# A change to a kernel

A Trainium2 kernel in raw Bass. Each change is traced through the code before it is run; then its result is given, and at the end why.

## The reference

~~~python
import numpy as np
import jax
import jax.numpy as jnp
def _softmax(x, axis=-1):
    return jax.nn.softmax(x, axis=axis)
def _gelu(x):
    return jax.nn.gelu(x, approximate=True)
def _silu(x):
    return jax.nn.silu(x)
def _sigmoid(x):
    return jax.nn.sigmoid(x)
def _layernorm(x, axis=-1, eps=1e-05):
    m = jnp.mean(x, axis=axis, keepdims=True)
    v = jnp.var(x, axis=axis, keepdims=True)
    return (x - m) / jnp.sqrt(v + eps)
def _scatter_add(tgt, idx, src, axis=0):
    return tgt.at[idx].add(src)
def _segment_sum(src, seg, n):
    return jax.ops.segment_sum(src, seg, n)
kernel_name = 'mk_adj_ffn_d1_adj_r2_2ec9cd'
def setup_inputs(seed: int=0):
    np.random.seed(seed)
    _w = jnp.asarray
    def _rec_inputs():
        import jax
        import jax.numpy as jnp
        _gk = jax.random.key(seed)
        x = -0.0005207 + 1.001 * jax.random.normal(jax.random.fold_in(_gk, 1), (4096, 128), jnp.float32)
        _w = (1.0 + jnp.arange(4096, dtype=jnp.float32)) ** (-0.5)
        _w = _w / _w.mean()
        _pij = jnp.clip(0.000976562 * _w[:, None] * _w[None, :], 0.0, 1.0)
        _a = jax.random.uniform(jax.random.fold_in(_gk, 2), (4096, 4096)) < _pij
        adj = _a.astype(jnp.int32)
        return (x, adj)
    x, adj = _rec_inputs()
    def _L0_gnn_setup():
        import jax, jax.numpy as jnp
        import numpy as np
        N, D, H = (4096, 128, 128)
        NEG_BIG = -1000000000.0
        LEAKY_SLOPE = 0.01
        key = jax.random.key(seed)
        ks = jax.random.split(key, 6)
        inlayer = jax.random.normal(ks[0], (N, D), jnp.float32)
        inlayer2 = jax.random.normal(ks[1], (N, D), jnp.float32)
        adj_mat = jax.random.randint(ks[2], (N, N), 0, 2, jnp.int32)
        W = jax.random.uniform(ks[3], (H, D), jnp.float32, -1.0, 1.0) * np.float32(np.sqrt(6.0 / (D + H)))
        b = jnp.zeros((H,), jnp.float32)
        w1 = jax.random.uniform(ks[4], (H,), jnp.float32, -1.0, 1.0) * np.float32(np.sqrt(6.0 / (H + 1)))
        b1 = jnp.zeros((1,), jnp.float32)
        w2 = jax.random.uniform(ks[5], (H,), jnp.float32, -1.0, 1.0) * np.float32(np.sqrt(6.0 / (H + 1)))
        b2 = jnp.zeros((1,), jnp.float32)
        return {'inlayer': inlayer, 'inlayer2': inlayer2, 'adj_mat': adj_mat, 'W': W, 'b': b, 'w1': w1, 'b1': b1, 'w2': w2, 'b2': b2}
    _L0_gnn_all = _L0_gnn_setup()
    _L0_gnn_in = {k: v for k, v in _L0_gnn_all.items() if k in ('inlayer2', 'W', 'b', 'w1', 'b1', 'w2', 'b2')}
    del _L0_gnn_all
    def _L0_ffn_setup():
        import jax, jax.numpy as jnp
        import numpy as np
        B, T, D, H, E = (16, 2048, 128, 256, 8)
        key = jax.random.key(seed)
        ks = jax.random.split(key, 5)
        x = jax.random.normal(ks[0], (B, T, D), dtype=jnp.float32)
        gate_w = jax.random.normal(ks[1], (D, E), dtype=jnp.float32) * 0.02
        gate_b = jnp.zeros((E,), dtype=jnp.float32)
        W1 = jax.random.normal(ks[2], (E, D, H), dtype=jnp.float32) * 0.02
        b1 = jnp.zeros((E, H), dtype=jnp.float32)
        W2 = jax.random.normal(ks[3], (E, H, D), dtype=jnp.float32) * 0.02
        b2 = jnp.zeros((E, D), dtype=jnp.float32)
        return {'x': x, 'gate_w': gate_w, 'gate_b': gate_b, 'W1': W1, 'b1': b1, 'W2': W2, 'b2': b2}
    _L0_ffn_all = _L0_ffn_setup()
    _L0_ffn_in = {k: v for k, v in _L0_ffn_all.items() if k in ('gate_w', 'gate_b', 'W1', 'b1', 'W2', 'b2')}
    del _L0_ffn_all
    return {'x': x, 'adj': adj, 'L0_gnn_inlayer2': _L0_gnn_in['inlayer2'], 'L0_gnn_W': _L0_gnn_in['W'], 'L0_gnn_b': _L0_gnn_in['b'], 'L0_gnn_w1': _L0_gnn_in['w1'], 'L0_gnn_b1': _L0_gnn_in['b1'], 'L0_gnn_w2': _L0_gnn_in['w2'], 'L0_gnn_b2': _L0_gnn_in['b2'], 'L0_ffn_gate_w': _L0_ffn_in['gate_w'], 'L0_ffn_gate_b': _L0_ffn_in['gate_b'], 'L0_ffn_W1': _L0_ffn_in['W1'], 'L0_ffn_b1': _L0_ffn_in['b1'], 'L0_ffn_W2': _L0_ffn_in['W2'], 'L0_ffn_b2': _L0_ffn_in['b2']}
def reference(x, adj, L0_gnn_inlayer2, L0_gnn_W, L0_gnn_b, L0_gnn_w1, L0_gnn_b1, L0_gnn_w2, L0_gnn_b2, L0_ffn_gate_w, L0_ffn_gate_b, L0_ffn_W1, L0_ffn_b1, L0_ffn_W2, L0_ffn_b2):
    import jax
    import jax.numpy as jnp
    def _L0_gnn_ref(inlayer, inlayer2, adj_mat, W, b, w1, b1, w2, b2):
        import jax, jax.numpy as jnp
        import numpy as np
        N, D, H = (4096, 128, 128)
        NEG_BIG = -1000000000.0
        LEAKY_SLOPE = 0.01
        h = inlayer2 @ W.T + b
        f1 = h @ w1 + b1
        f2 = h @ w2 + b2
        logits = f1[:, None] + f2[None, :]
        bias_mat = NEG_BIG * (1.0 - (adj_mat > 0).astype(jnp.float32))
        coefs = jax.nn.softmax(jax.nn.leaky_relu(logits, LEAKY_SLOPE) + bias_mat, axis=-1)
        vals = coefs @ inlayer
        return vals
    def _L0_ffn_ref(x, gate_w, gate_b, W1, b1, W2, b2):
        import jax, jax.numpy as jnp
        import numpy as np
        B, T, D, H, E = (16, 2048, 128, 256, 8)
        Bb, Tt, Dd = x.shape
        Ee = gate_w.shape[1]
        xf = x.reshape(-1, Dd)
        N = xf.shape[0]
        logits = xf @ gate_w + gate_b
        probs = jax.nn.softmax(logits, axis=-1)
        top2_vals, top2_idx = jax.lax.top_k(probs, 2)
        cw = jnp.zeros((N, Ee), dtype=xf.dtype).at[jnp.arange(N)[:, None], top2_idx].add(top2_vals)
        def step(acc, params):
            w1, bb1, w2, bb2, we = params
            h = jax.nn.gelu(xf @ w1 + bb1, approximate=False)
            y = h @ w2 + bb2
            return (acc + we[:, None] * y, None)
        out, _ = jax.lax.scan(step, jnp.zeros_like(xf), (W1, b1, W2, b2, cw.T))
        return out.reshape(Bb, Tt, Dd)
    x = x + _L0_gnn_ref(_layernorm(x, axis=-1), L0_gnn_inlayer2, adj, L0_gnn_W, L0_gnn_b, L0_gnn_w1, L0_gnn_b1, L0_gnn_w2, L0_gnn_b2)
    x = x + _L0_ffn_ref(_layernorm(x, axis=-1)[None], L0_ffn_gate_w, L0_ffn_gate_b, L0_ffn_W1, L0_ffn_b1, L0_ffn_W2, L0_ffn_b2)[0]
    return x
_drawn_inputs = setup_inputs
def setup_inputs(seed=0):
    import zlib
    import numpy as np
    out = dict(_drawn_inputs(seed))
    spreads = {'L0_gnn_b': (0.0, 0.1),
     'L0_ffn_gate_b': (0.0, 0.585),
     'L0_ffn_b1': (0.0, 0.8),
     'L0_ffn_b2': (0.0, 0.436)}
    factors = {'L0_ffn_gate_w': 3.314, 'L0_ffn_W1': 7.767, 'L0_ffn_W2': 7.089}
    for name, (base, spread) in spreads.items():
        noise = np.random.default_rng([zlib.crc32(name.encode()), seed]).standard_normal(out[name].shape)
        drawn = base * np.exp(spread * noise) if base else spread * noise
        out[name] = jnp.asarray(drawn.astype(out[name].dtype))
    for name, factor in factors.items():
        out[name] = (out[name] * factor).astype(out[name].dtype)
    return out
~~~

## The kernel

This version passes the check below. Parts that the changes do not touch are left out, as marked.

~~~python
from contextlib import ExitStack
import concourse.bass as bass
from concourse import mybir
P = 128
ALU = mybir.AluOpType
ACT = mybir.ActivationFunctionType
F32 = mybir.dt.float32
F16 = mybir.dt.float16
U8 = mybir.dt.uint8
U32 = mybir.dt.uint32
I32 = mybir.dt.int32
AX_X = mybir.AxisListType.X
RMAX = bass.bass_isa.ReduceOp.max
SLOPE = 0.01
STEEP = 1.0 - SLOPE
LN_EPS = 1e-5
X_SCALE = 1024.0
# ... lines 18 to 23 stand in the diff
    E, _, H = W1.shape
    NK = N // P
    ST = 512
    NS = N // ST
    TS = ST // P
    Q = 4
    QJ = N // Q
    NB = QJ // P
    PR = 128
    NP = ST // PR
# ... lines 34 to 36 left out
    CR = 5
    FC = H // P
    LAG = 2
    RW = D + 4
# ... lines 41 to 49 left out
    GROUP = ((0, CH * TS), (CH * TS, HEAD * TS), (HEAD * TS, HEAD * TS + TS), (HEAD * TS + TS, NK))
    NT = (2 * HEAD * ST + E * (TW - 1)) // TW
    STEPS_D = [(s, e) for s in range(HEAD, NS) for e in range(E)]
    ND = len(STEPS_D)
    NT1 = CH * ST * 2 // TW + E - 1
# ... lines 55 to 58 left out
    with ExitStack() as ctx:
        def sb(name, shape, dt=F32):
            return ctx.enter_context(nc.sbuf_tensor(name, shape, dt))
        def sem(name):
            return ctx.enter_context(nc.semaphore(name))
        bank = ctx.enter_context(nc.psum_tensor("bank", [P, 8, 512], F32))
        maskT = sb("maskT", [P, 2, ST // 32, NB, 32, 4], U8)
        mask = sb("mask", [P, SLOTS, PS_, QJ], U8)
        g_row = sb("g_row", [P, N])
        Y = sb("Y", [P, NK, D])
        x2 = sb("x2", [P, NK, D])
        share1 = sb("share1", [P, N])
        rows = sb("rows", [P, NK, RW])
        share3 = sb("share3", [P, N])
        c = sb("c", [P, CR, ST])
# ... lines 74 to 79 stand in the diff
        x_j = share3[:, :].rearrange("p (k d) -> p k d", d=D)
        w1raw = share3[:, 0:E * H].rearrange("p (e f) -> p e f", e=E)
        w2raw = share3[:, E * H:2 * E * H].rearrange("p (c d) -> p c d", d=D)
        ones = sb("ones", [P, P])
        ident = sb("ident", [P, P])
        ident16 = sb("ident16", [P, P], F16)
# ... lines 86 to 92 left out
        f1_col = sb("f1_col", [P, NK])
        f2_col = sb("f2_col", [P, NK])
        nf2 = sb("nf2", [P, NK])
        part_max = sb("part_max", [P, 3])
        all_max = sb("all_max", [P, 3])
        tmp = sb("tmp", [P, 8])
        bias_g = sb("bias_g", [P, 1])
        bias_r = sb("bias_r", [P, 1])
        bias_u = sb("bias_u", [P, 1])
# ... lines 102 to 104 left out
        gate_hl = sb("gate_hl", [P, 2 * E], F16)
        lgl = sb("lgl", [P, TS, E])
        r_col = sb("r_col", [P, NK])
        u_col = sb("u_col", [P, NK])
        ru = sb("ru", [P, NK])
        nmru = sb("nmru", [P, NK])
        nmrs = sb("nmrs", [P, NK])
        st1 = sb("st1", [P, NK, 6])
        mv1 = sb("mv1", [P, NK, 2])
        sd1 = sb("sd1", [P, NK])
        rs1 = sb("rs1", [P, NK])
        all_rows = sb("all_rows", [P, D])
        oT = sb("oT", [P, ST])
        empty = sb("empty", [P, ST], F16)
        steep_e = sb("steep_e", [P, 1])
        all_h = sb("all_h", [P, D + 1], F16)
        all_l = sb("all_l", [P, D + 1], F16)
        rinv = sb("rinv", [P, TS])
        st2 = sb("st2", [P, TS, 6])
        mv2 = sb("mv2", [P, TS, 2])
        sd2 = sb("sd2", [P, TS])
        warm = sb("warm", [P, 1])
        rs2 = sb("rs2", [P, TS])
# ... lines 128 to 133 stand in the diff
        b1_sb = sb("b1_sb", [E * FC, P])
        b1T = sb("b1T", [P, E * FC])
        b2hl = sb("b2hl", [2, E * D], F16)
        upper = sb("upper", [2, 1])
        lower = sb("lower", [2, 1])
        ones16 = sb("ones16", [P, P], F16)
        scale16 = sb("scale16", [2, P], F16)
        before32 = sb("before32", [P, P])
        before16 = sb("before16", [P, P], F16)
# ... lines 143 to 147 left out
        at = [0]
        def carve(words):
            at[0] += words
            return hid[:, at[0] - words:at[0]]
        xt = carve(XR * TP * RW).rearrange("p (r s w) -> p r s w", r=XR, s=TP)
        xt16 = xt.bitcast(F16)
        xt_id = xt.bitcast(I32)
        xtT = carve(2 * TW).bitcast(F16).rearrange("p (r v t) -> p r v t", r=2, v=2)
        hd = carve(GR * FC * ST).rearrange("p (r f t) -> p r f t", r=GR, f=FC)
        hw = HR * FC * TW // 2
        h = g_row[:, 0:2 * FC * TW].rearrange("p (r f t) -> p r f t", r=2, f=FC)
        hh, hl = (g_row[:, 2 * FC * TW + v * hw:2 * FC * TW + (v + 1) * hw].bitcast(F16).rearrange(
            "p (r f t) -> p r f t", r=HR, f=FC) for v in range(2))
        y_sb = Y[:].rearrange("p k d -> p (k d)")[:, 0:YR * TP * D].rearrange("p (r s d) -> p r s d", r=YR, s=TP)
# ... lines 162 to 231 left out
        bias_ready = sem("bias_ready")
        f1row_ready = sem("f1row_ready")
        grow_ready = sem("grow_ready")
        ru_exp = sem("ru_exp")
        mv1_ready = sem("mv1_ready")
        sd1_ready = sem("sd1_ready")
        nmrs_ready = sem("nmrs_ready")
        rs1_ready = sem("rs1_ready")
# ... lines 240 to 246 stand in the diff
        whi_made = sem("whi_made")
        b1_ready = sem("b1_ready")
        b1_copied = sem("b1_copied")
        dve_step = sem("dve_step")
        turned = sem("turned")
        c_ready = sem("c_ready")
        c_used = sem("c_used")
# ... lines 254 to 302 left out
        def need(eng, s, v):
            if not (isinstance(v, int) and v <= 0):
                eng.wait_ge(s, v)
        def by_chunk(t):
            return t.rearrange("(q b a e) d -> q a b e d", q=Q, b=NB, a=32, e=4)
        dst_k = lambda t, q: t[32 * q:32 * q + 32].rearrange("a (b e) d -> a b (e d)", e=4)
        by_k = lambda t: t.rearrange("(p k) d -> p k d", p=P)
        adj_v = adj.rearrange("(t s i) (q j) -> t q i s j", s=ST // 32, i=32, q=Q)
        out_v = out.rearrange("(n t p) d -> n p t d", t=TS, p=P)
        sums = bank[:, 5:8:2, :].rearrange("p b (t c) -> p b t c", c=256)
        ROWS = (1, 2, 5, 6, 7, 4)
        AHEAD = 8
# ... lines 315 to 323 left out
        def _(sp):
            half = NK // 2
            sp.dma_start(W_sb[:], gnn_w).then_inc(small_in, 16)
            for v, src in enumerate((gnn_w1, gnn_w2)):
                sp.dma_start(w_col[:, v:v + 1], src.rearrange("(p a) -> p a", a=1)).then_inc(small_in, 16)
            for n in range(2):
                part = slice(n * half, (n + 1) * half)
                sp.dma_start(in2_j[:, part], by_k(in2)[:, part]).then_inc(in2_in[n], 16)
# ... lines 332 to 338 stand in the diff
            sp.dma_start(w2raw, W2.rearrange("e (c f) d -> f (e c) d", c=FC)).then_inc(w_in, 16)
            sp.dma_start(b2_raw, b2.rearrange("(a e) d -> a (e d)", a=1)).then_inc(b2_in, 16)
            sp.wait_ge(b2_lo, 1)
            sp.dma_start(b2hl[1:2], b2_low).then_inc(b2_split, 16)
            sp.wait_ge(fill_made, 1)
            sorted_p = sorted_x.rearrange("(n p) w -> p n w", p=P)
            for n0 in range(0, NT * TP, YR * TP):
                n1 = min(n0 + YR * TP, NT * TP)
                sp.dma_start(sorted_p[:, n0:n1], fill[:, 0:n1 - n0]).then_inc(filled, 16)
            def store_dense(s):
                sp.wait_ge(dadded, (s - HEAD + 1) * E)
                sp.dma_start(out_v[s], x2[:, s * TS:s * TS + TS, :]).then_inc(out_done, 16)
            for t in range(NT):
                if t == 0:
                    for s_in in sorted_in:
                        sp.wait_ge(s_in, 16 * HEAD * TS)
                    sp.wait_ge(turned, NS * NP)
                if t >= XR:
                    sp.wait_ge(y_out[(t - XR) % YR], 16 * TP * ((t - XR) // YR + 1))
                sp.dma_start(xt[:, t % XR].rearrange("p s w -> p (s w)"),
                             sorted_x[TW * t:TW * t + TW].rearrange("(p s) w -> p (s w)", s=TP)).then_inc(xt_in[t % XR], 16)
            choice_v = choice_y[0:2 * N].rearrange("(v n t p) d -> n v p t d", v=2, t=TS, p=P)
            for t1, s0, s1 in ((NT1, 0, CH), (NT, CH, HEAD)):
                for t in range(t1 - YR, t1):
                    sp.wait_ge(y_out[t % YR], 16 * TP * (t // YR + 1))
                for s in range(s0, s1):
                    for v in range(2):
                        sp.dma_start(yin[s][:, v], choice_v[s, v]).then_inc(yin_in[s], 16)
            store_dense(HEAD)
            for s in range(HEAD // 2):
                sp.wait_ge(out_added, s + 1)
                sp.dma_start(out_v[s], x2[:, s * TS:s * TS + TS, :]).then_inc(out_done, 16)
            store_dense(HEAD + 1)
            for s in range(HEAD // 2, HEAD):
                sp.wait_ge(late_out, s - HEAD // 2 + 1)
                sp.dma_start(out_v[s], x2[:, s * TS:s * TS + TS, :]).then_inc(out_done, 16)
            sp.wait_ge(out_done, 16 * NS)
        @block.gpsimd
        def _(pool):
            pool.memset(lower[:], 1.0).then_inc(pool_step, 1)
            pool.memset(ident[:], 0.0).then_inc(pool_step, 1)
# ... lines 380 to 383 left out
            pool.affine_select(out=ident[:], in_=ident[:], compare_op=ALU.not_equal, fill=1.0, base=0,
                               pattern=[[-1, P]], channel_multiplier=1).then_inc(pool_step, 1)
            pool.wait_ge(pool_step, 3)
            pool.tensor_copy(ident16[:], ident[:])
# ... lines 388 to 394 stand in the diff
            pool.affine_select(out=lower[:], in_=lower[:], compare_op=ALU.is_ge, fill=0.0, base=-1,
                               pattern=[[0, 1]], channel_multiplier=1).then_inc(pool_step, 1)
            pool.wait_ge(pool_step, 5)
            pool.tensor_scalar(upper[:], lower[:], -1.0, 1.0, ALU.mult, ALU.add).then_inc(pool_step, 1)
            def load_adj(s, par):
                need(pool, turned, (s - 1) * NP)
                for q in range(Q):
                    pool.dma_start(mask[32 * q:32 * q + 32, par * NP:par * NP + NP].rearrange("a p s j -> a (p s) j"),
                                   adj_v[s, q]).then_inc(adj_in[par], 16)
            for n in range(2):
                part = slice(n * NB // 2, (n + 1) * NB // 2)
                for q in range(Q):
                    pool.dma_start(dst_k(x_j, q)[:, part],
                                   by_chunk(x)[q].rearrange("a b e d -> a b (e d)")[:, part]).then_inc(xj_in[n], 16)
# ... lines 409 to 416 left out
            def split(raw, hi, lo, done):
# ... lines 418 to 420 left out
                pool.tensor_copy(hi, raw).then_inc(w_step, 1)
                pool.wait_ge(w_step, 2 * n + 2)
                pool.tensor_tensor(lo, raw, hi, ALU.subtract).then_inc(done, 1)
# ... lines 424 to 430 left out
            pool.memset(rows[:, :, D + 1:RW], 0.0)
# ... lines 432 to 434 left out
            pool.affine_select(out=earlier[:], in_=earlier[:], compare_op=ALU.is_ge, fill=0.0, base=-1,
                               pattern=[[1, E], [-1, E]], channel_multiplier=0)
            pool.iota(row_id, [[P, NK]], base=0, channel_multiplier=1)
            pool.iota(tile_i[:], [[1, NT]], base=0, channel_multiplier=0).then_inc(pool_step, 1)
# ... lines 439 to 444 stand in the diff
                                        in_=rows[:, n], in_offset=None).then_inc(sorted_in[v], 16)
            def second_ids(r):
                n0, n1 = GROUP[r]
                pool.wait_ge(sorted_in[0], 16 * n1)
                pool.tensor_scalar(row_id[:, n0:n1], row_id[:, n0:n1], float(N), None, ALU.add)
# ... lines 450 to 480 left out
            pool.tensor_copy(x2[:, (NS - 1) * TS:NS * TS, :], xs[:]).then_inc(x2_kept, 1)
            for t in range(NT):
                place_choice(t)
            for s in range(HEAD // 2):
                part = slice(s * TS, s * TS + TS)
                pool.wait_ge(yin_in[s], 32)
                pool.tensor_tensor(yin[s][:, 0], yin[s][:, 0], yin[s][:, 1], ALU.add).then_inc(first_added, 1)
                pool.wait_ge(first_added, s + 1)
                pool.tensor_tensor(x2[:, part], x2[:, part], yin[s][:, 0], ALU.add).then_inc(out_added, 1)
        @block.scalar
        def _(act):
# ... lines 492 to 502 left out
            in2T_t = in2T.rearrange("d (b e q a1 a0) -> d a0 e q b a1", a0=8, e=4, q=Q, b=NB)
            for b in range(NB):
                act.wait_ge(in2t_ready, b + 1)
                act.activation(in2T_t[:, b], bank[:, TURN[b % 4], :].rearrange("p (e q b a) -> p e q b a", e=4, q=Q, b=NB),
                               ACT.Copy).then_inc(in2t_act, 1)
            act.wait_ge(b1_ready, 1)
            act.activation(b1T[:], bank[:, 3, 0:E * FC], ACT.Copy).then_inc(b1_copied, 1)
            act.wait_ge(mv1_ready, 1)
            act.activation(sd1[:], mv1[:, :, 1], ACT.Sqrt, bias=eps[:]).then_inc(sd1_ready, 1)
            def normed(k0, k1):
                for k in range(k0, k1):
                    act.activation(xin[:, k], x_j[:, k], ACT.Identity, bias=nmrs[:, k:k + 1],
                                   scale=rs1[:, k:k + 1]).then_inc(xin_made, 1)
            act.wait_ge(nmrs_ready, 1)
            normed(0, NK // 2)
            act.wait_ge(bias_ready, 1)
            act.activation(r_col[:], f2_col[:], ACT.Exp, bias=bias_r[:], scale=-STEEP).then_inc(ru_exp, 1)
# ... lines 520 to 527 stand in the diff
                act.wait_ge(c_used, s * NK + NK)
                act.activation(oT[:], bank[:, par, :], ACT.Copy).then_inc(oT_copied, 1)
                need(act, n_ready, s)
                act.activation(empty[:], bank[:, par, :], ACT.Relu, bias=ident[:, D - 1:D], scale=steep_e[:]).then_inc(empty_ready, 1)
            def post_b(s):
                act.wait_ge(xs_ready, s + 1)
                act.activation(x2[:, bass.ds(s * TS, TS), :], xs[:], ACT.Copy).then_inc(x2_kept, 1)
            def post_std(s):
                act.wait_ge(mv2_ready, s + 1)
                act.activation(sd2[:], mv2[:, :, 1], ACT.Sqrt, bias=eps2[:], scale=X_SCALE ** -2).then_inc(sd2_ready, 1)
            def post_c(s):
                if s < NS - 1:
                    act.wait_ge(x2_kept, s + 1)
                need(act, xld_ready, s)
                act.wait_ge(nmr_ready, s + 1)
                for t in range(TS):
                    ins = act.activation(xn2[:, t], xs[:, t], ACT.Identity, bias=nmr[:, t:t + 1], scale=rs2[:, t:t + 1])
                ins.then_inc(xn2_ready, 1)
                act.wait_ge(xn2_ready, s + 1)
                act.activation(rows16[:, s * TS:s * TS + TS, 0:D], xn2[:], ACT.Copy).then_inc(xtok_ready, 1)
            def post_d(s):
# ... lines 549 to 553 left out
                act.activation(xT_of(s).rearrange("p v t -> p (v t)"), bank[:, 5, :].bitcast(F16), ACT.Copy).then_inc(xtc_ready, 1)
# ... lines 555 to 558 left out
            def gelu_dense(j):
                e = STEPS_D[j][1]
                for f in range(FC):
                    act.wait_ge(dh_ready, FC * j + f + 1)
                    need(act, dlow_done, j + 1 - GR)
                    act.activation(hd[:, j % GR, f], bank[:, HD[ITEMS.index(("dense", j)) % 2][f], :], ACT.Gelu,
                                   bias=b1T[:, FC * e + f:FC * e + f + 1], scale=1.0 / (X_SCALE * W_SCALE)).then_inc(dgelu_done, 1)
            def high_dense(j):
                act.wait_ge(dgelu_done, FC * (j + 1))
                need(act, d2_done, j + 1 - HRD)
                act.activation(hdh[:, j % HRD], hd[:, j % GR], ACT.Copy, scale=C_SCALE).then_inc(dhigh_done, 1)
            def supertile(s, first=False, last=False):
                par = s % 2
# ... lines 572 to 579 stand in the diff
                        post_a(s - 1, 1 - par)
                    if p == 2 and not first:
                        post_b(s - 1)
                    if p == 3 and not first:
                        post_std(s - 1)
                    if p == 4 and not first:
                        post_c(s - 1)
                    if p == 5 and not first:
                        post_d(s - 1)
                    if p == 6 and s == NS - 1:
                        act.wait_ge(turned, NS * NP)
                        act.wait_ge(c_ready, s * NK)
# ... lines 592 to 594 left out
                        route_exp(2)
                    if p == 1 and s == 2:
                        act.wait_ge(w_in, 32)
                        act.activation(w1h[:], w1raw, ACT.Copy, scale=W_SCALE).then_inc(whi_made, 1)
# ... lines 599 to 605 stand in the diff
            for s in range(1, NS):
                supertile(s)
            post_a(NS - 1, 1)
            experts = []
            def copy_x(t):
                act.wait_ge(turned_x, t + 1)
                need(act, h_ready, t - 1)
                act.activation(xtT[:, t % 2].rearrange("p v t -> p (v t)"), bank[:, TX, 0:TW].bitcast(F16),
                               ACT.Copy).then_inc(xtT_ready, 1)
            def gelu(t):
                act.wait_ge(h_ready, t + 1)
                need(act, hl_done, t - 1)
                for f in range(FC):
                    ins = act.activation(h[:, t % 2, f], bank[:, HB[(FIRST + t) % 2], TW * f:TW * f + TW], ACT.Gelu,
                                         bias=b1T[:, bass.ds(experts[t] * FC + f, 1)], scale=1.0 / (X_SCALE * W_SCALE))
# ... lines 621 to 646 left out
        def _(dve):
            steps = [0, 0]
            def link(ins):
                steps[0] += 1
                ins.then_inc(dve_step, 1)
                dve.wait_ge(dve_step, steps[0])
# ... lines 653 to 660 left out
            dve.tensor_copy(G12[:], bank[:, 4, 0:4]).then_inc(g_copied, 1)
# ... lines 662 to 664 left out
            at = maskT[:].rearrange("p r s b i e -> p r s b e i")
            at32v = maskT[:].rearrange("p r s b i e -> p r s (b i e)").bitcast(U32)
            mask32 = mask[:].rearrange("p r s j -> p r (s j)").bitcast(U32)
            def turn(n, p, par):
                if isinstance(n, int) and n == 0:
                    dve.wait_ge(adj_part[par * NP + p], 64)
                else:
                    dve.wait_ge(adj_in[par], 64 * n)
                dve.transpose(at32v[:, par, PS_ * p:PS_ * p + PS_, :].rearrange("p s w -> p (s w)"),
                              mask32[:, par * NP + p]).then_inc(turned, 1)
            def stats(k0, k1):
                for k in range(k0, k1):
                    ins = dve.bn_stats(st1[:, k], x_j[:, k])
# ... lines 678 to 681 left out
            link(last)
            for k in range(NK):
                ins = dve.bn_aggr(mv1[:, k], st1[:, k])
# ... lines 685 to 688 left out
            dve.scalar_tensor_tensor(nmrs[:], mv1[:, :, 0], -1.0, rs1[:], ALU.mult, ALU.mult).then_inc(nmrs_ready, 1)
# ... lines 690 to 692 left out
            f12 = bank[:, 4, 32:32 + 2 * NK].rearrange("p (k v) -> p v k", v=2)
            dve.tensor_copy(f1_col[:], f12[:, 0])
            dve.tensor_copy(f2_col[:], f12[:, 1])
            link(dve.tensor_scalar(nf2[:], f12[:, 1], -1.0, None, ALU.mult))
# ... lines 697 to 700 left out
            F1, F2, NF2 = all_max[:, 0:1], all_max[:, 1:2], all_max[:, 2:3]
            tt = lambda o, a, b, op: dve.tensor_tensor(o, a, b, op)
            link(tt(tmp[:, 0:1], c12[:, 0:1], c12[:, 1:2], ALU.add))
            tt(tmp[:, 1:2], tmp[:, 0:1], F2, ALU.add)
# ... lines 705 to 724 stand in the diff
                dve.wait_ge(n_ready, s + 1)
                if s < NS - 1:
                    ins = dve.reciprocal(rinv[:].rearrange("p (b t) -> p b t", b=2), sums[:, :, :, D])
                else:
# ... lines 729 to 731 left out
            def post_sum(s):
                dve.wait_ge(rinv_ready, s + 1)
                for t in range(TS):
                    own = x2[:, s * TS + t] if isinstance(s, int) else x2[:, bass.ds(s * TS + t, 1), :].squeeze(1)
                    ins = dve.scalar_tensor_tensor(xs[:, t], sums[:, t // 2, t % 2, 0:D], rinv[:, t:t + 1],
                                                   own, ALU.mult, ALU.add)
                ins.then_inc(xs_ready, 1)
            def post_b(s, n):
                if n == 0:
                    dve.wait_ge(xs_ready, s + 1)
                    for t in range(TS):
                        ins = dve.bn_stats(st2[:, t], xs[:, t])
# ... lines 744 to 753 left out
            def post_c(s):
                part = slice(s * TS, s * TS + TS)
                dve.wait_ge(xtok_ready, s + 1)
                dve.tensor_tensor(rows16[:, part, D:2 * D], xn2[:], rows16[:, part, 0:D], ALU.subtract).then_inc(xld_ready, 1)
            def post_d(s):
                halves = bank[:, 7, 0:2 * TS * E].rearrange("p (t v e) -> p t v e", v=2, e=E)
                dve.wait_ge(lgp_ready, s + 1)
                dve.scalar_tensor_tensor(lgl[:], halves[:, :, 1], 1.0 / (X_SCALE * W_SCALE),
                                         gateb_sb[:].unsqueeze(1).to_broadcast([P, TS, E]),
                                         ALU.mult, ALU.add).then_inc(post_step, 1)
                dve.wait_ge(post_step, s * POST + POST)
                dve.scalar_tensor_tensor(lg[:, s * TS:s * TS + TS, :], halves[:, :, 0], 1.0 / (X_SCALE * W_SCALE),
                                         lgl[:], ALU.mult, ALU.add).then_inc(lg_kept, 1)
            def route_a(r):
# ... lines 768 to 771 left out
                tt(L, L, rowv[:, 0, n0:n1].unsqueeze(2).to_broadcast([P, n1 - n0, E]), ALU.subtract).then_inc(lgd_ready, 1)
            def route_b(r):
# ... lines 774 to 817 left out
                tt(sel16[:, n0:n1, :], s1, s2, ALU.add).then_inc(sel_ready, 1)
# ... lines 819 to 880 left out
                dve.tensor_scalar(slot_i[:, :, n0:n1], slot[:, :, n0:n1], 0.0, None,
                                  ALU.add).then_inc(slot_ready, 1)
# ... lines 883 to 891 left out
                dve.tensor_reduce(tile_e, past, AX_X, ALU.add)
                done = mark(dve.tensor_reduce(tile_e2, past2, AX_X, ALU.add))
                yield
                dve.wait_ge(dve_step, done)
                done = mark(dve.scalar_tensor_tensor(tile_e, past[:, :, E - 1], -float(E), tile_e, ALU.mult, ALU.add))
                yield
                dve.wait_ge(dve_step, done)
                done = mark(tt(tile_e, tile_e, tile_e2, ALU.add))
# ... lines 900 to 905 left out
            routers = [route_b(r) for r in range(4)]
            def supertile(s, first=False, last=False):
                par = s % 2
                for k in range(NK):
# ... lines 910 to 923 stand in the diff
                    if k in turns and not last:
                        turn((s + 1) // 2, turns.index(k), 1 - par)
                    if not first and k == 8:
                        post_a(s - 1)
                    if not first and k == 10:
                        dve.wait_ge(xn_in, 16)
                        need(dve, x2_kept, s - 1)
                        post_sum(s - 1)
                    if not first and k in BN:
                        post_b(s - 1, BN.index(k))
                    if not first and k == 23:
                        post_c(s - 1)
                    if not first and k == 30:
                        post_d(s - 1)
                    if s == 2 and 16 <= k < 24:
                        v, q = (k - 16) // 4, k % 4
                        if v == 0:
                            raw, hi, lo = (w.rearrange("p a b -> p (a b)")[:, 512 * q:512 * q + 512] for w in (w1raw, w1h[:], w1l[:]))
                        else:
                            raw, hi, lo = (w[:, 4 * q:4 * q + 4] for w in (w2raw, w2hl[:, :, 0, :], w2hl[:, :, 1, :]))
                        dve.wait_ge(whi_made, v + 1)
                        ins = dve.scalar_tensor_tensor(lo, raw, W_SCALE, hi, ALU.mult, ALU.subtract)
                        if k % 4 == 3:
                            ins.then_inc(wsplit, 1)
                    if s == 2 and k == 26:
                        dve.wait_ge(b2_hi, 1)
                        dve.wait_ge(wsplit, 2)
                        dve.scalar_tensor_tensor(b2_low, b2_raw, W_SCALE, b2hl[0:1], ALU.mult, ALU.subtract).then_inc(b2_lo, 1)
# ... lines 952 to 961 left out
            def mean_rows():
# ... lines 963 to 967 left out
                dve.tensor_tensor(all_l[:, 0:D], all_rows[:], all_h[:, 0:D], ALU.subtract).then_inc(all_ready, 1)
# ... lines 969 to 974 left out
            def low(t):
                dve.wait_ge(hh_done, t + 1)
                dve.scalar_tensor_tensor(hl[:, t % HR], h[:, t % 2], C_SCALE, hh[:, t % HR], ALU.mult,
                                         ALU.subtract).then_inc(hl_done, 1)
# ... lines 979 to 985 left out
            def low_dense(j):
                dve.wait_ge(dhigh_done, j + 1)
                dve.scalar_tensor_tensor(hdl[:, j % HRD], hd[:, j % GR], C_SCALE, hdh[:, j % HRD], ALU.mult,
                                         ALU.subtract).then_inc(dlow_done, 1)
            def add_dense(j):
# ... lines 991 to 996 left out
                for i in range(TS):
                    n = s * TS + i
                    ins = dve.scalar_tensor_tensor(x2[:, n], bank[:, YB[ITEMS.index(("dense", j)) % 2], D * i:D * i + D],
# ... lines 1000 to 1044 left out
            for s in range(HEAD // 2, HEAD):
                part = slice(s * TS, s * TS + TS)
                dve.wait_ge(yin_in[s], 32)
                dve.tensor_tensor(x2[:, part], x2[:, part], yin[s][:, 0], ALU.add).then_inc(late_added, 1)
                dve.wait_ge(late_added, s - HEAD // 2 + 1)
                dve.tensor_tensor(x2[:, part], x2[:, part], yin[s][:, 1], ALU.add).then_inc(late_out, 1)
        @block.tensor
        def _(pe):
            mm = pe.matmul
            pe.wait_ge(brep_done, 1)
            mm(bank[:, 4, 0:2], W_sb[:], w_col[:], start=True, stop=True)
            mm(bank[:, 4, 2:4], b_rep, w_col[:], start=True, stop=True).then_inc(gc_done, 1)
            pe.wait_ge(pool_const, 1)
            def turn_in2(b):
                pe.wait_ge(in2_in[b // (NB // 2)], 16)
# ... lines 1060 to 1069 left out
            pe.wait_ge(in2t_act, NB)
# ... lines 1071 to 1075 left out
            pe.transpose(bank[:, 3, 0:E * FC], b1_sb[:], ident[0:E * FC, 0:E * FC]).then_inc(b1_ready, 1)
# ... lines 1077 to 1114 left out
            def rank(r):
# ... lines 1116 to 1120 left out
                for n in range(n1 - 1):
                    m0 = max(n + 1, n0)
                    mm(bank[:, 4, m0 * E:n1 * E].rearrange("p (n e) -> p n e", e=E), ones16[:],
                       sel16[:, n, :].unsqueeze(1).to_broadcast([P, n1 - m0, E]), start=False, stop=(n == n1 - 2))
                for n in range(n1):
                    ins = mm(bank[:, 4, ST - E:ST], ones16[:], sel16[:, n, :], start=(n == 0), stop=(n == n1 - 1))
# ... lines 1127 to 1137 left out
            def ffn1_dense(i, j):
# ... lines 1139 to 1141 left out
                for f in range(FC):
                    wh, wl = w1h[:, e, P * f:P * f + P], w1l[:, e, P * f:P * f + P]
                    dst, x = bank[:, HD[i % 2][f], :], xT_of(s)
                    mm(dst, wh, x[:, 0], start=True, stop=False)
                    mm(dst, wh, x[:, 1], start=False, stop=False)
                    mm(dst, wl, x[:, 0], start=False, stop=True).then_inc(dh_ready, 1)
# ... lines 1148 to 1157 stand in the diff
                            ins.then_inc(S_ready, 1)
                    if first and k in (17, 19):
                        f1_row((k - 5) // 2)
                    if not first and k == 4:
                        post_a(s - 1)
                    if not first and k == 24:
                        post_b(s - 1)
                    if not first and k == 27:
# ... lines 1166 to 1180 left out
            for s in range(NS):
                supertile(s, first=(s == 0), last=(s == NS - 1))
# ... lines 1183 to 1295 left out
~~~

## The check

Each version is built for the chip and then run in the instruction-level simulator with its race detector on. The run must end, and the outputs must be finite and agree with the reference within bounds. A version can fail by a data race, a semaphore race, a deadlock, NaN or inf, wrong values, a read of memory that it has not written, or a refusal by the build. The simulator fills memory that was never written with NaN and refuses most reads of bytes that still belong to an earlier tile.

## Change 1, to the kernel above

~~~diff
--- before.py
+++ after.py
@@ -18,6 +18,9 @@
 W_SCALE = 256.0
 C_SCALE = 64.0
 ROUND = 2.0 ** 23
+C_LIFT = 10.0
+Y_LIFT = 8.25
+BELOW = 1.0 - 2.0 ** -11
 def gnn_moe_kernel(nc, x, adj, in2, gnn_w, gnn_b, gnn_w1, gnn_b1, gnn_w2, gnn_b2,
                    gate_w, gate_b, W1, b1, W2, b2, sorted_x, choice_y, out):
     N, D = x.shape
@@ -74,6 +77,13 @@
         w1h = sb("w1h", [P, E, H], F16)
         w1l = sb("w1l", [P, E, H], F16)
         w2hl = sb("w2hl", [P, E * FC, 2, D], F16)
+        r_word = sb("r_word", [P, NK])
+        halves_of = lambda w: w.bitcast(F16).rearrange("p (n v) -> p n v", v=2)
+        g_hi, g_lo = (halves_of(g_row[:])[:, :, v] for v in (1, 0))
+        r_hi, r_lo = (halves_of(r_word[:])[:, :, v] for v in (1, 0))
+        c_hi, c_lo = (c[:].bitcast(F16).rearrange("p r (n v) -> p r n v", v=2)[:, :, :, v] for v in (1, 0))
+        y_hi, y_lo = (Y[:].bitcast(F16)[:, :, v * D:v * D + D] for v in range(2))
+        yf = rows[:, :, 0:D]
         in2_j = share1[:, :].rearrange("p (k d) -> p k d", d=D)
         rows16 = rows[:, :, :].bitcast(F16)
         row_id = rows[:, :, D].bitcast(I32)
@@ -128,6 +138,7 @@
         xn2 = sb("xn2", [P, TS, D])
         xs = sb("xs", [P, TS, D])
         xT = sb("xT", [P, 2, ST], F16)
+        g_raw = [w[:].rearrange("p t d -> p (t d)") for w in (xs, xn2)]
         gate_sb = sb("gate_sb", [P, E])
         gateb_sb = sb("gateb_sb", [P, E])
         order = sb("order", [P, E])
@@ -240,7 +251,13 @@
         S_ready = sem("S_ready")
         xin_made = sem("xin_made")
         all_ready = sem("all_ready")
-        y_rows = sem("y_rows")
+        yf_made = sem("yf_made")
+        yh_made = sem("yh_made")
+        yl_first = sem("yl_first")
+        yl_made = sem("yl_made")
+        ghi_made = sem("ghi_made")
+        glo_first = sem("glo_first")
+        glo_made = sem("glo_made")
         w_step = sem("w_step")
         wsplit = sem("wsplit")
         gate_split = sem("gate_split")
@@ -332,7 +349,7 @@
             sp.wait_ge(f1row_ready, NB)
             sp.dma_start(x2[:], x.rearrange("(n p) d -> p n d", p=P)).then_inc(xn_in, 16)
             sp.wait_ge(c_used, NK)
-            sp.wait_ge(y_rows, NK + 1)
+            sp.wait_ge(yh_made, NK // 4)
             sp.wait_ge(S_ready, 1)
             sp.wait_ge(adj_in[0], 64)
             sp.dma_start(w1raw, W1.rearrange("e d f -> d e f")).then_inc(w_in, 16)
@@ -388,7 +405,7 @@
             pool.tensor_copy(back[:, 0:D - 1], ident[:, 0:D - 1])
             pool.tensor_scalar(back[:, D - 1:D], ident[:, D - 1:D], -1.0, None, ALU.add)
             pool.tensor_scalar(all_h[:, D:D + 1], ident[:, D - 1:D], float(N), None, ALU.mult)
-            pool.tensor_scalar(steep_e[:], ident[:, D - 1:D], -3e38, None, ALU.mult)
+            pool.tensor_scalar(steep_e[:], ident[:, D - 1:D], -1e25, None, ALU.mult)
             pool.tensor_copy(back[:, D:D + 1], ident[:, D - 1:D]).then_inc(pool_step, 1)
             pool.wait_ge(pool_step, 4)
             pool.drain().then_inc(pool_const, 1)
@@ -439,6 +456,14 @@
             pool.wait_ge(pool_step, 10)
             pool.tensor_copy(before16[:], before32[:])
             pool.tensor_copy(tile_no[:], tile_i[:]).then_inc(ranks_const, 1)
+            for q in range(1, NK // 4):
+                pool.wait_ge(yh_made, q + 1)
+                pool.tensor_tensor(y_lo[:, 4 * q:4 * q + 4], yf[:, 4 * q:4 * q + 4], y_hi[:, 4 * q:4 * q + 4],
+                                   ALU.subtract).then_inc(yl_made, 1)
+            for b in range(1, NB):
+                pool.wait_ge(ghi_made, b + 1)
+                part = slice(ST * b, ST * b + ST)
+                pool.tensor_tensor(g_lo[:, part], g_raw[b % 2], g_hi[:, part], ALU.subtract).then_inc(glo_made, 1)
             load_adj(3, 1)
             def place_row(v, n):
                 pool.indirect_dma_start(out=sorted_x, out_offset=bass.IndirectOffsetOnAxis(ap=slot_i[:, v, n:n + 1].bitcast(U32), axis=0),
@@ -520,8 +545,13 @@
             act.activation(u_col[:], f2_col[:], ACT.Exp, bias=bias_u[:]).then_inc(ru_exp, 1)
             def g_part(b):
                 act.wait_ge(f1row_ready, b + 1)
-                act.activation(g_row[:, ST * b:ST * b + ST], bank[:, ROWS[b % len(ROWS)], :],
+                if b == 2:
+                    act.wait_ge(glo_first, 1)
+                need(act, glo_made, b - 2)
+                act.activation(g_raw[b % 2], bank[:, ROWS[b % len(ROWS)], :],
                                ACT.Exp, bias=bias_g[:], scale=STEEP).then_inc(grow_ready, 1)
+                act.wait_ge(grow_ready, b + 1)
+                act.activation(g_hi[:, ST * b:ST * b + ST], g_raw[b % 2], ACT.Copy, scale=BELOW).then_inc(ghi_made, 1)
             g_part(0)
             normed(NK // 2, NK)
             def post_a(s, par):
@@ -572,8 +602,11 @@
                 for p in range(STEPS):
                     if first:
                         for k in range(AHEAD + 4 * p, min(AHEAD + 4 * p + 4, NK)):
-                            act.activation(Y[:, k, 0:D - 1], x_j[:, k, 0:D - 1], ACT.Identity, bias=nmru[:, k:k + 1],
-                                           scale=ru[:, k:k + 1]).then_inc(y_rows, 1)
+                            act.activation(yf[:, k, 0:D - 1], x_j[:, k, 0:D - 1], ACT.Identity, bias=nmru[:, k:k + 1],
+                                           scale=ru[:, k:k + 1]).then_inc(yf_made, 1)
+                            if k % 4 == 3:
+                                act.wait_ge(yf_made, k + 1 - AHEAD)
+                                act.activation(y_hi[:, k - 3:k + 1], yf[:, k - 3:k + 1], ACT.Copy).then_inc(yh_made, 1)
                     if p == 0 and s in (CH + 1, HEAD + 1):
                         route_exp((s - CH - 1) // 2)
                     if p == 0 and not first:
@@ -599,7 +632,7 @@
                         act.activation(w2hl[:, :, 0, :], w2raw, ACT.Copy, scale=W_SCALE).then_inc(whi_made, 1)
                         act.wait_ge(b2_in, 16)
                         act.activation(b2hl[0:1], b2_raw, ACT.Copy, scale=W_SCALE).then_inc(b2_hi, 1)
-            act.wait_ge(y_rows, AHEAD + 1)
+            act.wait_ge(yh_made, AHEAD // 4)
             supertile(0, first=True)
             for b in range(1, NB):
                 g_part(b)
@@ -705,20 +738,29 @@
             link(tt(tmp[:, 2:3], F2, NF2, ALU.add))
             link(tt(tmp[:, 3:4], tmp[:, 1:2], F1, ALU.add))
             link(tt(tmp[:, 4:5], tmp[:, 3:4], tmp[:, 2:3], ALU.max))
-            link(dve.tensor_scalar(tmp[:, 5:6], tmp[:, 4:5], STEEP, None, ALU.mult))
+            link(dve.tensor_scalar(tmp[:, 5:6], tmp[:, 4:5], STEEP, -C_LIFT, ALU.mult, ALU.add))
             dve.scalar_tensor_tensor(bias_g[:], tmp[:, 1:2], STEEP, tmp[:, 5:6], ALU.mult, ALU.subtract)
             dve.scalar_tensor_tensor(bias_r[:], F2, STEEP, tmp[:, 5:6], ALU.mult, ALU.subtract)
-            dve.tensor_scalar(bias_u[:], F2, -1.0, None, ALU.mult).then_inc(bias_ready, 1)
+            dve.tensor_scalar(bias_u[:], F2, -1.0, Y_LIFT, ALU.mult, ALU.add).then_inc(bias_ready, 1)
             turn(0, 2, 0)
             dve.wait_ge(ru_exp, 2)
-            dve.tensor_copy(Y[:, :, D - 1], u_col[:]).then_inc(y_rows, 1)
+            dve.tensor_copy(yf[:, :, D - 1], u_col[:])
+            dve.tensor_scalar(r_hi, r_col[:], BELOW, None, ALU.mult)
             link(dve.tensor_tensor(ru[:], rs1[:], u_col[:], ALU.mult))
             dve.scalar_tensor_tensor(nmru[:], mv1[:, :, 0], -1.0, ru[:], ALU.mult, ALU.mult)
-            def row_chunk(k):
-                dve.tensor_scalar(Y[:, k, 0:D - 1], x_j[:, k, 0:D - 1], mv1[:, k, 0:1], ru[:, k:k + 1],
-                                  ALU.subtract, ALU.mult).then_inc(y_rows, 1)
-            for k in range(AHEAD):
-                row_chunk(k)
+            dve.tensor_tensor(r_lo, r_col[:], r_hi, ALU.subtract)
+            def row_chunk(q):
+                for k in range(4 * q, 4 * q + 4):
+                    ins = dve.tensor_scalar(yf[:, k, 0:D - 1], x_j[:, k, 0:D - 1], mv1[:, k, 0:1], ru[:, k:k + 1],
+                                            ALU.subtract, ALU.mult)
+                link(ins)
+                dve.tensor_copy(y_hi[:, 4 * q:4 * q + 4], yf[:, 4 * q:4 * q + 4]).then_inc(yh_made, 1)
+            row_chunk(0)
+            dve.wait_ge(yh_made, 1)
+            dve.tensor_tensor(y_lo[:, 0:4], yf[:, 0:4], y_hi[:, 0:4], ALU.subtract).then_inc(yl_first, 1)
+            dve.wait_ge(ghi_made, 1)
+            dve.tensor_tensor(g_lo[:, 0:ST], g_raw[0], g_hi[:, 0:ST], ALU.subtract).then_inc(glo_first, 1)
+            row_chunk(1)
             turn(0, 3, 0)
             POST = 3
             def post_a(s):
@@ -910,14 +952,15 @@
                     if k == 0:
                         dve.wait_ge(turned, (s + 1) * NP)
                     if k == 0:
-                        dve.wait_ge(grow_ready, 1 if first else NB)
+                        dve.wait_ge(glo_first, 1)
+                        need(dve, glo_made, 0 if first else NB - 1)
                     need(dve, c_used, s * NK + k - CR + 1)
                     if not first and k in (BN[1], BN[3]):
                         dve.wait_ge(post_step, (s - 1) * POST + (1 if k == BN[1] else 2))
                     dve.scalar_tensor_tensor(
                         c[:, (s * NK + k) % CR].rearrange("p (s i) -> p s i", i=32),
-                        g_row[:, s * ST:s * ST + ST].rearrange("p (s i) -> p s i", i=32), r_col[:, k:k + 1],
-                        at[:, par, :, k // 4, k % 4, :], ALU.max, ALU.min).then_inc(c_ready, 1)
+                        g_row[:, s * ST:s * ST + ST].rearrange("p (s i) -> p s i", i=32), r_word[:, k:k + 1],
+                        at[:, par, :, k // 4, k % 4, :], ALU.max, ALU.mult).then_inc(c_ready, 1)
                     if s == 1 and k == 2:
                         mean_rows()
                     turns = FIRST_TURNS if first else TURNS
@@ -1148,10 +1191,15 @@
             def supertile(s, first=False, last=False):
                 par = s % 2
                 for k in range(NK):
-                    if first:
-                        pe.wait_ge(y_rows, k + 2)
+                    if first and k == 0:
+                        pe.wait_ge(yl_first, 1)
+                    if first and k % 4 == 0:
+                        need(pe, yl_made, k // 4)
                     pe.wait_ge(c_ready, s * NK + k + 1)
-                    mm(bank[:, par, :], Y[:, k], c[:, (s * NK + k) % CR], start=(k == 0), stop=(k == NK - 1)).then_inc(c_used, 1)
+                    hi, lo = (w[:, (s * NK + k) % CR] for w in (c_hi, c_lo))
+                    mm(bank[:, par, :], y_hi[:, k], hi, start=(k == 0), stop=False)
+                    mm(bank[:, par, :], y_hi[:, k], lo, start=False, stop=False)
+                    mm(bank[:, par, :], y_lo[:, k], hi, start=False, stop=(k == NK - 1)).then_inc(c_used, 1)
                     if first and 4 <= k < 8:
                         ins = row_sum(k)
                         if k == 7:
~~~

### Trace

1. Hunks in order.
   - Constants `C_LIFT`, `Y_LIFT`, `BELOW`.
   - SBUF: `r_word` (128 B per partition), fp16 views over `g_row`, `r_word`, `c`, `Y`, and `yf` over `rows[:, :, 0:D]`.
   - `g_raw` over `xs` and `xn2`.
   - Semaphores: `y_rows` out; `yf_made`, `yh_made`, `yl_first`, `yl_made`, `ghi_made`, `glo_first`, `glo_made` in.
   - sp waits `yh_made` 8 before loading `w1raw`.
   - `steep_e` factor -3e38 becomes -1e25.
   - pool: 7 `y_lo` and 7 `g_lo` subtractions before `load_adj(3, 1)`.
   - act: `g_part` through `g_raw`; `supertile` writes `yf` then `y_hi`; its start wait changes.
   - dve: lifts, `r_hi`/`r_lo`, `row_chunk(q)`, first lows, new waits, `ALU.min` becomes `ALU.mult`.
   - pe: one fp32 matmul per k becomes three fp16 matmuls into `bank[:, par, :]`.

2. Are the views well formed? `Y` is [P, 32, 128] fp32, hence [P, 32, 256] fp16; `y_hi` is elements 0:128, `y_lo` 128:256. `c` becomes [P, 5, 512, 2], high half v=1. An fp16 operand at a 2-byte address is element-aligned, which the Trainium skill (SBUF) allows. Each matmul writes 128 x 512 fp32, one bank. `g_raw` is 4*128 = 512 words, equal to ST. Legal.

3. Can `max` act on packed words? The upper half is a nonnegative fp16. Its bits put at most 248 into the fp32 exponent, so no word is an fp32 NaN or inf. `hi` is monotone in the source, so `max` picks the larger `hi`, then the larger `lo`. A negative `lo` would compare wrongly. `BELOW` removes g*2^-11, at least half an fp16 ulp, before rounding, so `hi <= g`. `ALU.mult` by mask 1 keeps the bits; by 0 it gives zero in both halves. `adj` holds only 0 and 1. VectorE computes in fp32, so copying the selected word is exact.

4. Does fp16 overflow? `tmp[:, 5:6]` is now STEEP*max - 10, and both biases subtract it, so g and r are at most e^10 = 22026. `u_col` is at most e^8.25 = 3828. A layer-normed value over 128 columns is at most 11.3, giving about 43200, below 65504. Low end: f1 and f2 have spread about 1.4 and extremes near 5. The selected c is at least r, about e^(10-9.9), near 1; u is near e^(-10+8.25) = 0.17. Lows sit on the 6e-8 subnormal grid, a relative 4e-7. The dropped lo*lo product is about 2^-22. Accurate enough.

5. Do the lifts cancel? The multiplier e^18.25 is on the sums of all columns of Y including D-1 (e^8.25 from Y, e^10 from `c`), and `rinv` divides by column D. An empty row sums to exact zero; relu(1 - 1e25*0) = 1, while a real sum near 0.2 gives 0. The largest sum, 22026*3828*4096 = 3.5e11, times 1e25 is 3.5e36, finite. The older factor would have overflowed here, so that hunk is required.

6. `yh_made` has two incrementers: can a wait be met by the wrong one? dve gives 1 and 2 in `row_chunk(0)` and `row_chunk(1)`. act gives 3 to 8 only after `act.wait_ge(yh_made, AHEAD // 4)`, that is 2. Values are ordered. Total is 8 = NK // 4, what sp waits for. Each later `y_hi` copy follows the last read of its `x_j` chunk, so the overwrite of `share3` by `w1raw` stays covered.

7. act, first trip p=0: k = 8..11, `yf_made` reaches 4 and the wait at k=11 is 11+1-8 = 4; middle k=19 waits 12; last k=31 waits 24. Column D-1 of `yf` and `nmru` were written by dve before the links in `row_chunk`, so act's wait for 2 covers them. `r_lo` reads `r_hi` after the link on `ru`, a later dve instruction, completes. dve's own `y_lo` waits `yh_made` 1.

8. PE k=0 waits `yl_first`; k=4 waits `yl_made` 1, k=16 waits 4, k=28 waits 7. Pool made entry q after `yh_made` q+1. Every count is exact. `c_used` rises on the third matmul only, so a `c` slot is not refilled while `c_hi` is still read. TensorE matmuls complete in program order by the Trainium skill (TensorE), so the last increment covers the first two. Start is only on the first `hi` at k=0, stop only on the final one at k=31.

9. `g_raw` reuse: b=1 takes slot 1 fresh. b=2 reuses slot 0 and waits `glo_first` 1. b=3 waits `glo_made` 1, the b=1 subtraction; b=7 waits 5. Pool b waits `ghi_made` b+1. dve supertile 0 reads only `g_row[:, 0:512]`, after `glo_first`; supertile 1 waits `glo_made` 7. `xs` is next written by `post_sum(0)` at k=10 of supertile 1 and `xn2` by `post_c(0)` later, both after 7.

10. `yf` against `rows16`: `post_c(0)` writes `rows16[:, 0:4, 0:D]` after supertile 0's sums, which need `yl_made` 7 and hence all `yf` reads. `row_id` and the memset use words D and D+1 up, disjoint. Where `xin` lies is left out; whether it shares `rows` cannot be settled here, and no printed line places it there.

11. Is there a cycle? Pool's `g_lo` for b=6 and 7 needs `f1_row(6)` and `f1_row(7)`, issued by PE at k=17 and 19 of supertile 0. PE there needs `yl_made` 4, from the pool loop that comes before the `g_lo` loop. That loop needs act's supertile 0, which waits only on `yh_made` and its own `yf_made`. Bank 2, reused by b=7, can be freed by `g_part(1)`, which follows act's supertile 0 and needs no PE step beyond row 1. dve waits `ghi_made` 1 before supertile 0; act reaches `g_part(0)` after `bias_ready` and `ru_exp`, without waiting on `yh_made`. No cycle.

12. `load_adj(3, 1)` is now behind the pool loops. Its first consumers are the turns in supertile 2 (n = 1, parity 1), while the loops end once PE passes k=19 of supertile 0. Only prefetch is lost. Earlier pool waits in the omitted lines cannot be read; `turned` 4 for a parity 0 reload would be met by `turn(0, 3, 0)`, ahead of dve's supertile.

13. Bank 1 at supertile 1: its first matmul waits `c_ready`, which follows `glo_made` 7, hence `ghi_made` 8 and `grow_ready` 8. act's reads of the row banks are finished. `grow_ready` still rises when the Exp has read the bank, so `f1_row` may rely on it.

14. Weighing: no printed line gives a fault. The riskiest new access is the `yf` scratch in `rows`, closed for later writers by `need(pe, yl_made, k // 4)`; the unseen home of `xin` is the residual risk, followed by fp16 range, closed by the e^10 and 11.3*e^8.25 bounds. The forecast is that the version passes.

Verdict before the run: it passes the check (chance of passing: 83 in 100).

### Result

The version passed the check. It also gave the right result on a Trainium2 chip.

## Why change 1 passed

A near version produced NaN or inf:

~~~text
NonfiniteError: dt.float32@bank_set:[[4096, 128], [1, 512]]_scaled_and_biased has 512 nonfinite elements, 0.78125%
~~~

From that version to this one:

~~~diff
--- before.py
+++ after.py
@@ -406,5 +406,5 @@
             pool.tensor_scalar(back[:, D - 1:D], ident[:, D - 1:D], -1.0, None, ALU.add)
             pool.tensor_scalar(all_h[:, D:D + 1], ident[:, D - 1:D], float(N), None, ALU.mult)
-            pool.tensor_scalar(steep_e[:], ident[:, D - 1:D], -3e38, None, ALU.mult)
+            pool.tensor_scalar(steep_e[:], ident[:, D - 1:D], -1e25, None, ALU.mult)
             pool.tensor_copy(back[:, D:D + 1], ident[:, D - 1:D]).then_inc(pool_step, 1)
             pool.wait_ge(pool_step, 4)
~~~

The easiest place to break is the empty-row test, `ACT.Relu, bias=ident[:, D - 1:D], scale=steep_e[:]`. `ident[:, D - 1:D]` is nonzero only on partition 127, where the bank holds the softmax weight sums. `-C_LIFT` and `Y_LIFT` raise those sums by e^18.25, about 8.4e7.

The largest finite fp32 is 3.4e38, so a factor of -3e38 leaves room only for sums up to 1.13. The near version's message fits: 128 by 512 is 65536 elements, 512 of them are 0.78125%, and that is one partition's 512 columns. The location is in the name: a bank value, scaled and biased, which is this activation's intermediate. Relu would have turned minus infinity into 0, but the simulator checks the value before the function.

With `-1e25`, even the bound 22026 * 3828 * 4096, about 3.5e11, gives 3.5e36, which is finite. An empty row is still exactly 0 and yields 1, because the mask now multiplies by 0. Any sum above 1e-25 yields 0.

The deciding rule comes from the message and fp32 range: scale times input must stay finite. The ScalarE page supplies the formula `func(scale * in + bias)`. The kernel before the change carried the same -3e38 line and was protected by unlifted exponents, which left its sums about 8.4e7 times smaller. What the near version does on a chip: not run.

The trace in hindsight. The forecast was right. Step 5 decided it: it bounded the lifted sum at 3.5e11, found 3.5e36 with the new factor, and said the older factor would overflow, which the near run confirms. The counts of steps 6 to 9 recompute: `yh_made` ends at 8, `yf_made` at 24, `glo_made` at 7.

The pass settles the open doubt of step 10, the unseen place of `xin`, for this build. Steps 11 and 12 rested partly on left-out waits, those of `f1_row` and of the pool queue. Step 4's logit spread near 1.4 and extremes near 5, and step 5's sum near 0.2, were estimates; that the -1e25 product stays finite needs only the upper bounds.

To carry over. When a change rescales an accumulated sum, follow it to every later multiply by a large constant and recompute scale times the largest sum against fp32's limit, even where the function applied afterwards would clamp the result.
